# A change to a kernel

A Trainium2 kernel in raw Bass. Each change is traced through the code before it is run; then its result is given, and at the end why.

## The inputs

From the reference program:

~~~python
kernel_name = 'mk_vit_tower_d1_tok_img512_r4_83a207'
~~~

The reference program's inputs, by name, type and shape:

~~~text
x: float32 [64, 3, 112, 112]
L0_tok_W_patch: float32 [768, 128]
L0_tok_b_patch: float32 [128]
L0_tok_pos_embed: float32 [1, 49, 128]
L0_tok_W_coord: float32 [128, 8]
L0_tok_b_coord: float32 [8]
L0_tok_W_spinor: float32 [128, 4]
L0_tok_b_spinor: float32 [4]
L0_tok_W_embed: float32 [8, 128]
L0_tok_b_embed: float32 [128]
L0_tok_ln_gamma: float32 [128]
L0_tok_ln_beta: float32 [128]
L0_tok_W_out: float32 [128, 128]
L0_tok_b_out: float32 [128]
L0_attn_Lambda_re: float32 [128, 64]
L0_attn_Lambda_im: float32 [128, 64]
L0_attn_P: float32 [128, 64, 2]
L0_attn_B: float32 [128, 64, 2]
L0_attn_C: float32 [128, 64, 2]
L0_attn_D: float32 [128]
L0_attn_log_step: float32 [128]
L0_ffn_gate_w: float32 [8, 128]
L0_ffn_gate_b: float32 [8]
L0_ffn_sw1: float32 [2, 512, 128]
L0_ffn_sb1: float32 [2, 512]
L0_ffn_sw2: float32 [2, 128, 512]
L0_ffn_sb2: float32 [2, 128]
L0_ffn_rw1: float32 [8, 512, 128]
L0_ffn_rb1: float32 [8, 512]
L0_ffn_rw2: float32 [8, 128, 512]
L0_ffn_rb2: float32 [8, 128]
~~~

## The kernel

This version passes the check below. Parts that the changes do not touch are left out, as marked.

~~~python
from contextlib import ExitStack
import concourse.bass as bass
from concourse import mybir
F32 = mybir.dt.float32
F32R = mybir.dt.float32r
ALU = mybir.AluOpType
ACT = mybir.ActivationFunctionType
AX = mybir.AxisListType
B, C, IMG, P = 64, 3, 112, 16
NH = IMG // P
L = NH * NH
D = 128
DC, DS = 8, 4
N = 64
F = 512
FO = F // 128
NS, E = 2, 8
NX = NS + E
T = B * L
PAIR = 2 * L
NPAIR = B // 2
GP = 4
GT = GP * PAIR
NG = T // GT
TILES = 4
TI = B // TILES
TR = TI * NH
HR = TR // 2
KT = C * 2
HP = D // 2
CH = HP // TILES
CONV_H = 16
CONVS = D // CONV_H
HB = 4
HALF = HB // 2
W_CONV = NX
W_OUT = 3
LN_EPS = 1e-5
KIND = 8
# ... lines 40 to 42 left out
NV = V_B1 + NX * FO
def tower(nc, x, W_patch, b_patch, pos_embed, W_coord, b_coord, W_spinor, b_spinor, W_embed, b_embed,
# ... lines 45 to 47 left out
    with ctx:
        base = (nc.sbuf_base + 31) // 32 * 32
        end = {}
        def place(name, shape, region, dt=F32):
            size = 4
            for n in shape[1:]:
                size *= n
            at = end[region]
            end[region] = (at + size + 31) // 32 * 32
            return nc.alloc_sbuf_tensor_at(name, shape, dt, offset=at)
        def region(name, start, size):
            end[name] = start
            return start + size
        def sem(name):
            return ctx.enter_context(nc.semaphore(name))
        at = base
        SA, SB_, SC, SH = 4 * F * NX * 4, PAIR * D * 4, 2 * NX * F * 4, NPAIR * D * 4
        region("w", at, SA); at = region("a", at, SA)
        region("y", at, SB_); region("cw", at + 2 * T * 4, 0); region("gt", at + 2 * T * 4 + E * GT * 4, 0); region("b1", at, 0); at = region("b", at, SB_)
        region("su", at, SC); region("cv", at, 0); region("st", at, SC); at = region("g", at, SC)
        at = region("h", at, SH)
        region("o", at, SH); at = region("u", at, SH)
# ... lines 70 to 76 left out
        xnT = [place(f"xnT{i}", [D, GT], "a") for i in range(2)]
        vrows = place("vrows", [NV, D], "su")
        prow = place("prow", [L, D], "su")
        wcrow = place("wcrow", [D, DC], "su")
        wcT = place("wcT", [DC, D], "su")
        we = place("we", [DC, D], "su")
        bccol = place("bccol", [DC, 1], "su")
        gwrow = place("gwrow", [E, D], "su")
        lre = place("lre", [HP, 128], "su")
        lim = place("lim", [HP, 128], "su")
        praw = place("praw", [HP, 128, 2], "su")
        braw = place("braw", [HP, 128, 2], "su")
        craw = place("craw", [HP, 128, 2], "su")
        lsraw = place("lsraw", [HP, 2], "su")
        lsrep = place("lsrep", [HP, 2, N], "su")
        kk = place("kk", [L, D, KIND], "a")
        zeros = place("zeros", [L, D], "su")
        Wp = place("Wp", [128, KT, D], "a")
        wout = place("wout", [D, D], "a")
        wce = place("wce", [D, D], "a")
        assert end["a"] <= end["w"] + SA, (end["a"] - end["w"], SA)
        w1h = place("w1h", [D, NX, F], "w", F32R)
        w1l = place("w1l", [D, NX, F], "w", F32R)
        w2h = place("w2h", [128, NX, FO, D], "w", F32R)
        w2l = place("w2l", [128, NX, FO, D], "w", F32R)
        Tt = place("Tt", [PAIR, HB, PAIR, D // HB], "b")
# ... lines 103 to 107 left out
        lg = place("lg", [PAIR, GP, E], "gt")
        pr = place("pr", [PAIR, GP, E], "gt")
        eq = place("eq", [PAIR, GP, E], "gt")
        rank = place("rank", [PAIR, GP, E], "gt")
        hot = [place(f"hot{i}", [PAIR, GP, E], "gt") for i in range(2)]
        cw = place("cw", [PAIR, GP, E], "gt")
        red = place("red", [PAIR, GP], "gt")
        cwT = place("cwT", [GP * E, PAIR], "gt")
        assert end["gt"] <= end["b"], (end["gt"], end["b"])
        VR = place("VR", [128, HP, 2 * KIND], "b1")
        VQ = place("VQ", [128, HP, 2 * KIND], "b1")
        bT = place("bT", [128, CH, L], "b1")
        dT = place("dT", [128, CH, L], "b1")
        end["kt"] = end["b1"]
        kt = place("kt", [L, 12, D], "kt")
        RT = place("RT", [128, CH, L], "b1")
        QT = place("QT", [128, CH, L], "b1")
        Vr = place("Vr", [128, HP, KIND], "su")
        Vq = place("Vq", [128, HP, KIND], "su")
        prod = place("prod", [128, 14, HP], "su")
        par = place("par", [128, 8, HP], "b1")
        skip = place("skip", [L, D], "b1")
        assert end["b1"] <= end["b"] - SB_ // 2, (end["b1"], end["b"])
        raw1 = place("raw1", [128, NX * FO, D], "st")
        raw2 = place("raw2", [D, NX, F], "st")
        cv = [place(f"cv{i}", [128, 4 * PAIR], "cv") for i in range(2)]
        gf = [place(f"gf{i}", [128, FO, GT], "g") for i in range(2)]
        gh = [place(f"gh{i}", [128, FO, GT], "g", F32R) for i in range(2)]
# ... lines 136 to 142 left out
        wsp = place("wsp", [D, DS], "k")
        brow = place("brow", [1, 2, D], "su")
        bsp = place("bsp", [PAIR, DS], "k")
        gbb = place("gbb", [PAIR, E], "k")
# ... lines 147 to 154 left out
        a1 = place("a1", [128, HP], "k")
        a2 = place("a2", [128, HP], "k")
        eps = place("eps", [PAIR, 2 * GP], "k")
        mhalf = place("mhalf", [PAIR, 2 * GP], "k")
# ... lines 159 to 171 left out
        kpad = nc.dram_tensor("kpad", [HB, 2 * L, D // HB], F32).ap()
        cwd = nc.dram_tensor("cwd", [NG, GP, E, PAIR], F32).ap()
        bank = [ctx.enter_context(nc.psum_tensor(f"bank{i}", [128, 512], F32)) for i in range(8)]
        ld_par, ld_tok, ld_vec, ld_wp = sem("ld_par"), sem("ld_tok"), sem("ld_vec"), sem("ld_wp")
        ld_x = [sem(f"ld_x{c}") for c in range(C)]
        ld_raw, ld_skip, ld_zero, ld_zero0 = sem("ld_raw"), sem("ld_skip"), sem("ld_zero"), sem("ld_zero0")
        ld_toep = [sem(f"ld_toep{i}") for i in range(HB)]
        ld_cw = [sem(f"ld_cw{e}") for e in range(E)]
        st_zero, st_k, st_cw, st_out = sem("st_zero"), sem("st_k"), sem("st_cw"), sem("st_out")
        lsrep_ready, par_T, ls_T, vec_T = sem("lsrep_ready"), sem("par_T"), sem("ls_T"), sem("vec_T")
        wcT_ready, wce_T, tok_const, s2_ready = sem("wcT_ready"), sem("wce_T"), sem("tok_const"), sem("s2_ready")
        zero_ready, v_zeroed, pool_const = sem("zero_ready"), sem("v_zeroed"), sem("pool_const")
        bias_ready = sem("bias_ready")
        b_ready, sq_ready, rec_ready, r_ready, q_ready = (sem(n) for n in ("b_ready", "sq_ready", "rec_ready", "r_ready", "q_ready"))
        cauchy_done, kk_ready, at_ready, k_T, k_ready = (sem(n) for n in ("cauchy_done", "kk_ready", "at_ready", "k_T", "k_ready"))
        tp_done = [sem(f"tp_done{i}") for i in range(2)]
        tp_copied = [sem(f"tp_copied{i}") for i in range(2)]
        x_sorted = [sem(f"x_sorted{c}") for c in range(C)]
        proj_done, xT_ready, a_done, mani_read, xtok_ready, xtok_used, xn_ready = (
            [sem(f"{n}{i}") for i in range(2)] for n in
            ("proj_done", "xT_ready", "a_done", "mani_read", "xtok_ready", "xtok_used", "xn_ready"))
        xnT_done, xnT_ready, wout_done, h_ready, u_ready = (
            [sem(f"{n}{i}") for i in range(2)] for n in
            ("xnT_done", "xnT_ready", "wout_done", "h_ready", "u_ready"))
        stats_ready, rstd_ready = ([sem(f"{n}{i}") for i in range(2)] for n in ("stats_ready", "rstd_ready"))
        w_T, w_hi, w_lo = sem("w_T"), sem("w_hi"), sem("w_lo")
        conv_done, conv_copied, conv_T, conv_read = sem("conv_done"), sem("conv_copied"), sem("conv_T"), sem("conv_read")
        stats2, rstd2, y_ready, y_T, yh_ready, yl_ready = (sem(n) for n in ("stats2", "rstd2", "y_ready", "y_T", "yh_ready", "yl_ready"))
        gate_done, lg_ready, exp_ready, cw_ready, cw_T, cwT_ready = (sem(n) for n in ("gate_done", "lg_ready", "exp_ready", "cw_ready", "cw_T", "cwT_ready"))
        up_done, act_done, split_done, down_done = sem("up_done"), sem("act_done"), sem("split_done"), sem("down_done")
        scaled, added, out_T, out_ready = sem("scaled"), sem("added"), sem("out_T"), sem("out_ready")
        block = ctx.enter_context(nc.Block())
        def weights(i, w1, w2):
            return w1[:, i, :] if i < NX else w2[:, i - NX, :, :].rearrange("p o d -> p (o d)")
        def rows(v):
            return v.unsqueeze(0)
        def conv_weights(i):
            return W_CONV + i * (2 * NX - W_CONV) // CONVS
        def conv_channel(i):
            return (i * CONV_H + D // 2) % D
        def pairs(k, half):
            return bass.ds(2 * GP * k + GP * half, GP)
        @block.sync
        def _(sp_):
            def load_x(k, c):
                src = x[bass.ds(TI * k, TI), c].rearrange("b (p i) w -> b p (i w)", p=NH)
                sp_.dma_start(Xc[c][:, :], src).then_inc(ld_x[c], 16)
            def load(dst, src, s):
                sp_.dma_start(dst, src).then_inc(s, 16)
            for c in range(C):
                load_x(0, c)
# ... lines 223 to 233 left out
            load(gbb[:, :], rows(gate_b).broadcast_to([PAIR, E]), ld_tok)
            sp_.wait_ge(zero_ready, 1)
            sp_.dma_start(kpad[:, L:2 * L, :].rearrange("b l d -> l b d"),
                          zeros[:, :].rearrange("l (b d) -> l b d", b=HB)).then_inc(st_zero, 16)
# ... lines 238 to 244 left out
            for dst, src in ((raw1[:, 0:NS * FO, :], sw1), (raw1[:, NS * FO:NX * FO, :], rw1)):
                sp_.dma_start(dst, src.rearrange("e (o p) d -> p (e o) d", p=128)).then_inc(ld_raw, 16)
            for dst, src in ((raw2[:, 0:NS, :], sw2), (raw2[:, NS:NX, :], rw2)):
                sp_.dma_start(dst, src.rearrange("e d f -> d e f")).then_inc(ld_raw, 16)
            sp_.wait_ge(st_zero, 16)
            def zero_block(b, lo, hi, s):
                src = kpad[lo:hi, L:2 * L, :].rearrange("b l h -> b (l h)").unsqueeze(0).broadcast_to([L, hi - lo, L * D // HB])
                dst = Tt[b * L:(b + 1) * L, lo:hi, b * L:(b + 1) * L, :].rearrange("m b l h -> m b (l h)")
                sp_.dma_start(dst, src).then_inc(s, 16)
            def toeplitz(block):
                for b in range(2):
                    src = bass.AP(kpad.tensor, block * 2 * L * (D // HB), [[D // HB, L], [1, L * D // HB]])
                    dst = Tt[b * L:(b + 1) * L, block, (1 - b) * L:(2 - b) * L, :].rearrange("m l h -> m (l h)")
                    sp_.dma_start(dst, src).then_inc(ld_toep[block], 16)
            zero_block(0, HALF, HB, ld_zero)
            sp_.wait_ge(cauchy_done, TILES)
            zero_block(1, 0, HB, ld_zero)
            sp_.wait_ge(k_ready, 1)
            sp_.dma_start(kpad[:, 0:L, :].rearrange("b l d -> l b d"), ksb[:, :].rearrange("l (b d) -> l b d", b=HB)).then_inc(st_k, 16)
            sp_.wait_ge(st_k, 16)
# ... lines 265 to 269 left out
            def routing(c, first):
                sp_.wait_ge(cwT_ready, c + 1)
                sp_.dma_start(cwd[bass.ds(c, 1)].rearrange("c g e t -> (c g e) t"), cwT[:, :]).then_inc(st_cw, 16)
                sp_.wait_ge(st_cw, 16 * (c + 1))
                for e in range(E):
                    if not first:
                        sp_.wait_ge(scaled, 9 * (c - 1) + e + 2)
                    src = cwd[bass.ds(c, 1), :, e, :].broadcast_to([128, GP, PAIR])
                    sp_.dma_start(cwb[:, e, :].rearrange("p (g t) -> p g t", g=GP), src).then_inc(ld_cw[e], 16)
            def store(c):
                sp_.wait_ge(out_ready, c + 1)
                dst = out.rearrange("b l d -> (b l) d")[bass.ds(GT * c, GT), :].rearrange("(p i) d -> i p d", p=GP)
                sp_.dma_start(dst, osb[:, :, :]).then_inc(st_out, 16)
            routing(0, True)
            with sp_.Fori(1, NG) as c:
# ... lines 285 to 287 left out
            sp_.wait_ge(st_out, 16 * NG)
        @block.gpsimd
        def _(pool):
            def load(dst, src):
                pool.dma_start(dst, src).then_inc(ld_vec, 16)
            load(prow[:, :], pos_embed[0])
            for at, src in ((V_BPATCH, rows(b_patch)), (V_GAMMA, rows(ln_gamma)), (V_BETA, rows(ln_beta)), (V_RB2, rb2),
                            (V_SB2, sb2), (V_B1, sb1.rearrange("e (o p) -> (e o) p", p=128)),
                            (V_B1 + NS * FO, rb1.rearrange("e (o p) -> (e o) p", p=128))):
                load(vrows[at:at + src.shape[0], :], src)
            load(wcrow[:, :], W_coord)
            load(gwrow[:, :], gate_w)
            load(we[:, :], W_embed)
            load(bccol[:, :], b_coord.unsqueeze(1))
            nc.gpsimd.memset(skip[:, :], 0.0)
            nc.gpsimd.memset(zeros[:, :], 0.0).then_inc(zero_ready, 1)
            nc.gpsimd.memset(VR[:, :, :], 0.0)
            nc.gpsimd.memset(VQ[:, :, :], 0.0).then_inc(v_zeroed, 1)
            for e in range(E):
                nc.gpsimd.memset(rev[:, e:e + 1], float(E - e))
            nc.gpsimd.memset(none[:, :], 0.0)
            nc.gpsimd.memset(eps[:, :], LN_EPS)
            nc.gpsimd.memset(mhalf[:, :], -0.5).then_inc(pool_const, 1)
            pool.wait_ge(pool_const, 1)
            def inv_std(i, n):
                nc.gpsimd.tensor_tensor(rstd[i][:, 0:n], mv[i][:, 0:n, 1], eps[:, 0:n], ALU.add)
                pool.drain()
                return nc.gpsimd.tensor_tensor(rstd[i][:, 0:n], rstd[i][:, 0:n], mhalf[:, 0:n], ALU.pow)
            for k in range(TILES + 1):
                if k < TILES:
                    pool.wait_ge(rec_ready, k + 1)
                    pool.wait_ge(cauchy_done, k)
                    nc.gpsimd.tensor_tensor(QT[:, :, :], dT[:, :, :], bT[:, :, :], ALU.mult).then_inc(q_ready, 1)
                if k >= 1:
                    pool.wait_ge(stats_ready[1], k)
                    inv_std(1, 2 * GP).then_inc(rstd_ready[1], 1)
                if k < TILES:
                    pool.wait_ge(stats_ready[0], k + 1)
                    inv_std(0, 2 * GP).then_inc(rstd_ready[0], 1)
            def second_norm(c, first):
                pool.wait_ge(stats2, c + 1)
                if not first:
                    pool.wait_ge(y_ready, c)
                inv_std(0, GP)
                pool.drain()
                nc.gpsimd.tensor_tensor(shift[:, :], mv[0][:, 0:GP, 0], rstd[0][:, 0:GP], ALU.mult)
                pool.drain()
                nc.gpsimd.tensor_tensor(shift[:, :], none[:, :], shift[:, :], ALU.subtract).then_inc(rstd2, 1)
            def add_experts(c):
                for e in range(E):
                    pool.wait_ge(scaled, 9 * c + e + 2)
                    nc.gpsimd.tensor_tensor(acc[:, :], acc[:, :], tmp[e % 2][:, :], ALU.add).then_inc(added, 1)
                    pool.drain()
            second_norm(0, True)
            with pool.Fori(0, NG - 1) as c:
                second_norm(c + 1, False)
                add_experts(c)
            add_experts(NG - 1)
        @block.scalar
        def _(act):
            act.dma_start(ident[:, :], c_ident).then_inc(ld_par, 16)
            for dst, src in ((praw, P_), (braw, B_), (craw, C_)):
                act.dma_start(dst[:, :, :], src.rearrange("(a b) n t -> a (b n) t", b=2)).then_inc(ld_par, 16)
            for dst, src in ((lre, Lambda_re), (lim, Lambda_im)):
                act.dma_start(dst[:, :], src.rearrange("(a b) n -> a (b n)", b=2)).then_inc(ld_par, 16)
            def copy_patches(k, t):
                for i, (lo, hi) in enumerate(((0, 4), (4, NH))):
                    act.wait_ge(tp_done[i], KT * k + t + 1)
                    nc.scalar.copy(patchT[:, t, lo:hi, :].rearrange("p w r -> p (w r)"),
                                   bank[i][:, 0:(hi - lo) * TR]).then_inc(tp_copied[i], 1)
            def sort_pixels(k, c):
                act.wait_ge(ld_x[c], 16 * (k + 1))
                nc.scalar.copy(Xr[c][:, :, :, :].rearrange("r w i j -> r i w j"),
                               Xc[c][:, :].rearrange("r (i w j) -> r i w j", i=P, w=NH)).then_inc(x_sorted[c], 1)
            def back(k):
                for half in range(2):
                    act.wait_ge(xnT_done[half], k + 1)
                    nc.scalar.activation(xnT[half][:, :], bank[7 - half][:, 0:GT], ACT.Identity, scale=vcol[:, V_GAMMA:V_GAMMA + 1],
                                         bias=vcol[:, V_BETA:V_BETA + 1]).then_inc(xnT_ready[half], 1)
            def back_out(k):
                for half in range(2):
                    act.wait_ge(wout_done[half], k + 1)
                    nc.scalar.copy(h[:, pairs(k, half), :].rearrange("p g d -> p (g d)"), bank[4 + half][0:PAIR, :]).then_inc(h_ready[half], 1)
            def tile(k, first, more):
                for t in range(KT):
                    copy_patches(k, t)
                    if t == 1:
                        act.wait_ge(b_ready, k + 1)
                        nc.scalar.activation(dT[:, :, :], bT[:, :, :], ACT.Square).then_inc(sq_ready, 1)
                    if t == 3 and not first:
                        back(k - 1)
                    if t == 5 and not first:
                        back_out(k - 1)
                    if t % 2 == 1 and more:
                        sort_pixels(k + 1, t // 2)
                for half in range(2):
                    act.wait_ge(a_done[half], k + 1)
                    nc.scalar.copy(xtok[half][:, :, :].rearrange("p g d -> p (g d)"), bank[6 - 4 * half][0:PAIR, :]).then_inc(xtok_ready[half], 1)
                act.wait_ge(cauchy_done, k + 1)
                nc.scalar.copy(kk[:, bass.ds(2 * CH * k, 2 * CH), :].rearrange("p c v -> p (c v)"),
                               bank[3][0:L, 0:2 * CH * KIND]).then_inc(kk_ready, 1)
            for c in range(C):
                sort_pixels(0, c)
            act.wait_ge(ls_T, 1)
            nc.scalar.activation(s2[:, :], bank[4][:, 0:HP], ACT.Exp, scale=-1.0).then_inc(s2_ready, 1)
            tile(0, True, True)
            with act.Fori(1, TILES - 1) as k:
                tile(k, False, True)
            tile(TILES - 1, False, False)
            def high_weights(lo, hi):
                for i in range(lo, hi):
                    act.wait_ge(w_T, i + 1)
                    nc.scalar.copy(weights(i, w1h, w2h), bank[i % 3][:, :]).then_inc(w_hi, 1)
            high_weights(0, W_OUT)
            back(TILES - 1)
            back_out(TILES - 1)
            act.wait_ge(k_T, 1)
            nc.scalar.copy(ksb[:, :], bank[3][0:L, 384:512]).then_inc(k_ready, 1)
            high_weights(W_OUT, W_CONV)
            act.wait_ge(u_ready[0], TILES)
            act.wait_ge(u_ready[1], TILES)
            for i in range(CONVS):
                act.wait_ge(conv_done, i + 1)
                if i >= 2:
                    act.wait_ge(conv_T, i - 1)
                nc.scalar.copy(cv[i % 2][:, :].rearrange("p (s t) -> p s t", s=4),
                               bank[3 + 4 * (i % 2)][:, 0:4 * PAIR].rearrange("p (s t) -> p s t", s=4)[:, :, ::-1]).then_inc(conv_copied, 1)
                high_weights(conv_weights(i), conv_weights(i + 1))
            def norm(c, first):
                act.wait_ge(rstd2, c + 1)
                for g in range(GP):
                    last = nc.scalar.activation(yt[:, g, :], h[:, GP * c + g, :], ACT.Identity,
                                                scale=rstd[0][:, g:g + 1], bias=shift[:, g:g + 1])
                last.then_inc(y_ready, 1)
            def high_y(c, first):
                act.wait_ge(y_T, c + 1)
                if not first:
                    act.wait_ge(gate_done, c)
                    act.wait_ge(yl_ready, c)
                nc.scalar.copy(y32[:, :], bank[7][:, 0:GT])
                nc.scalar.copy(yh[:, bass.ds(GT * c, GT)], bank[7][:, 0:GT]).then_inc(yh_ready, 1)
            def exps(c):
                act.wait_ge(lg_ready, c + 1)
                nc.scalar.activation(pr[:, :, :], lg[:, :, :], ACT.Exp).then_inc(exp_ready, 1)
            def chunk(c, first, last):
                for e in range(NX):
# ... lines 434 to 439 left out
                    for o in range(FO):
                        act.wait_ge(up_done, FO * NX * c + FO * e + o + 1)
                        if o == 0 and not (first and e < 2):
                            act.wait_ge(split_done, 2 * (NX * c + e - 1))
                        b1 = vcol[:, V_B1 + FO * e + o:V_B1 + FO * e + o + 1]
                        gelu = nc.scalar.activation(gf[e % 2][:, o, :], bank[o][:, 0:GT], ACT.Gelu, bias=b1)
# ... lines 446 to 456 left out
        def _(dve):
            V = nc.vector
            dve.wait_ge(ld_par, 16 * 7)
            V.tensor_copy(lsrep[:, :, :], lsraw[:, :].unsqueeze(2).broadcast_to([HP, 2, N])).then_inc(lsrep_ready, 1)
            dve.wait_ge(par_T, 1)
            V.tensor_copy(par[:, :, :].rearrange("p a b -> p (a b)"), bank[7][:, :])
# ... lines 463 to 467 left out
            def over_l(v, k):
                return v[:, bass.ds(CH * k, CH)].unsqueeze(2).broadcast_to([128, CH, L])
            def cauchy_b(k):
                if not isinstance(k, int) or k > 0:
                    dve.wait_ge(q_ready, k)
                V.tensor_tensor(bT[:, :, :], over_l(s2, k), tan2[:, :].unsqueeze(1).broadcast_to([128, CH, L]), ALU.mult)
                dve.drain()
                V.tensor_tensor(bT[:, :, :], bT[:, :, :], over_l(par[:, 7, :], k), ALU.subtract).then_inc(b_ready, 1)
            def cauchy_r(k, first):
                dve.wait_ge(sq_ready, k + 1)
                V.tensor_tensor(dT[:, :, :], dT[:, :, :], over_l(a2, k), ALU.add)
                dve.drain()
                V.reciprocal(dT[:, :, :], dT[:, :, :]).then_inc(rec_ready, 1)
                dve.drain()
                if not first:
                    dve.wait_ge(cauchy_done, k)
                V.tensor_tensor(RT[:, :, :], dT[:, :, :], over_l(a1, k), ALU.mult).then_inc(r_ready, 1)
            def token_stats(i, at, src):
                for g in range(GP):
                    V.bn_stats(st[i][:, at + g, :], src(g))
                dve.drain()
                for g in range(GP):
                    last = V.bn_aggr(mv[i][:, at + g, :], st[i][:, at + g, :])
                return last
            def evacuate_x(k, half, first):
                dve.wait_ge(proj_done[half], k + 1)
                if not first:
                    dve.wait_ge(a_done[half], k)
                V.tensor_tensor(xT[half][:, :].rearrange("p (b h w) -> p b h w", b=HR // NH, h=NH),
                                bank[2 + half][:, 0:GT].rearrange("p (w b h) -> p b h w", w=NH, h=NH),
                                posb[:, :].rearrange("p (h w) -> p h w", h=NH).unsqueeze(1).broadcast_to([D, HR // NH, NH, NH]),
                                ALU.add).then_inc(xT_ready[half], 1)
            def spinors(k):
                dve.wait_ge(a_done[1], k + 1)
                V.tensor_tensor(sp[:, :, :], bank[7][0:PAIR, GT:GT + 2 * GP * DS].rearrange("p (g s) -> p g s", s=DS),
                                bsp[:, :].unsqueeze(1).broadcast_to([PAIR, 2 * GP, DS]), ALU.add)
                dve.drain()
                V.tensor_tensor(sp[:, :, :], sp[:, :, :], sp[:, :, :], ALU.mult)
                dve.drain()
                V.tensor_reduce(k0[:, :], sp[:, :, :], AX.X, ALU.add)
                dve.drain()
# ... lines 509 to 518 left out
            def first_norm(k):
                dve.wait_ge(rstd_ready[0], k + 1)
                for half in range(2):
                    for g in range(GP):
                        n = GP * half + g
                        last = V.tensor_scalar(xe[half][:, g, :], xe[half][:, g, :], mv[0][:, n, 0:1], rstd[0][:, n:n + 1],
                                               ALU.subtract, ALU.mult)
                    last.then_inc(xn_ready[half], 1)
            def output_stats(k):
                for half in range(2):
                    dve.wait_ge(h_ready[half], k + 1)
                    last = token_stats(1, GP * half, lambda g: h[:, 2 * GP * k + GP * half + g, :])
                last.then_inc(stats_ready[1], 1)
            def conv_input(k):
                dve.wait_ge(rstd_ready[1], k + 1)
                for half in range(2):
                    for g in range(GP):
                        n = GP * half + g
                        p = 2 * GP * k + n
                        last = V.tensor_scalar(u[:, p, :], h[:, p, :], mv[1][:, n, 0:1], rstd[1][:, n:n + 1], ALU.subtract, ALU.mult)
                    last.then_inc(u_ready[half], 1)
            def at_roots():
                dve.wait_ge(kk_ready, TILES)
                r00, i00, r01, i01, r10, i10, r11, i11 = (kk[:, :, i] for i in range(KIND))
                t = [kt[:, i, :] for i in range(12)]
                def tt(o, a, b, op):
                    V.tensor_tensor(t[o], a, b, op)
# ... lines 546 to 561 left out
                tt(10, t[0], t[1], ALU.subtract)
                V.tensor_tensor(t[11], t[2], t[3], ALU.add).then_inc(at_ready, 1)
            def low_weights(lo, hi):
                for i in range(lo, hi):
                    dve.wait_ge(w_hi, i + 1)
                    V.tensor_tensor(weights(i, w1l, w2l), bank[i % 3][:, :], weights(i, w1h, w2h).bitcast(F32),
                                    ALU.subtract).then_inc(w_lo, 1)
            def tile(k, first, more):
                if not first:
                    first_norm(k - 1)
                    cauchy_r(k, first)
                if not first:
                    output_stats(k - 1)
                for half in range(2):
                    evacuate_x(k, half, first)
                spinors(k)
                for half in range(2):
                    enhance(k, half)
                if more:
                    cauchy_b(k + 1)
                if not first:
                    conv_input(k - 1)
                if not more:
                    first_norm(k)
                    at_roots()
                    low_weights(0, 1)
                dve.drain()
# ... lines 589 to 594 left out
            for i, (p, q) in enumerate(products):
                V.tensor_tensor(prod[:, i, :], p, q, ALU.mult)
            V.memset(Vr[:, :, KIND - 1], 0.0)
            dve.drain()
            for i in range(7):
                V.tensor_tensor(Vr[:, :, i], prod[:, 2 * i, :], prod[:, 2 * i + 1, :], ALU.subtract if i in (1, 3, 5) else ALU.add)
            dve.drain()
            cauchy_r(0, True)
            V.tensor_copy(Vq[:, :, 0:KIND:2], Vr[:, :, 1:KIND:2])
            V.tensor_scalar(Vq[:, :, 1:KIND:2], Vr[:, :, 0:KIND:2], -1.0, None, ALU.mult)
            dve.drain()
            dve.wait_ge(v_zeroed, 1)
            for b in range(2):
                rows_ = slice(64 * b, 64 * b + 64)
                V.tensor_copy(VR[rows_, :, KIND * b:KIND * (b + 1)], Vr[rows_, :, :])
                V.tensor_copy(VQ[rows_, :, KIND * b:KIND * (b + 1)], Vq[rows_, :, :])
            dve.wait_ge(vec_T, 1)
            dve.wait_ge(ld_vec, 16 * 12)
            V.tensor_copy(vcol[:, :], bank[5][:, 0:NV])
            V.tensor_copy(wcT[:, :], bank[5][0:DC, 128:256])
            V.tensor_copy(gwT[:, :], bank[5][:, 256:256 + E]).then_inc(wcT_ready, 1)
            dve.drain()
            V.tensor_scalar(posb[:, :], bank[5][:, 64:64 + L], vcol[:, V_BPATCH:V_BPATCH + 1], None, ALU.add)
            V.tensor_tensor(sb2s[:, :], vcol[:, V_SB2:V_SB2 + 1], vcol[:, V_SB2 + 1:V_SB2 + 2], ALU.add)
            dve.wait_ge(wce_T, 1)
# ... lines 620 to 625 left out
            V.tensor_tensor(blo[:, :, :], brow[:, :, :], bhi[:, :, :].bitcast(F32), ALU.subtract).then_inc(bias_ready, 1)
            dve.wait_ge(pool_const, 1)
            dve.drain()
            tile(0, True, True)
            with dve.Fori(1, TILES - 1) as k:
                tile(k, False, True)
            tile(TILES - 1, False, False)
            output_stats(TILES - 1)
            low_weights(1, 4)
            conv_input(TILES - 1)
            low_weights(4, W_CONV)
            for i in range(CONVS):
# ... lines 638 to 643 left out
            def second_stats(c, first):
                if not first:
                    dve.wait_ge(y_ready, c)
                token_stats(0, 0, lambda g: h[:, GP * c + g, :]).then_inc(stats2, 1)
            def low_y(c):
                dve.wait_ge(yh_ready, c + 1)
                span = bass.ds(GT * c, GT)
                V.tensor_tensor(yl[:, span], y32[:, :], yh[:, span].bitcast(F32), ALU.subtract).then_inc(yl_ready, 1)
# ... lines 652 to 662 left out
            def wide(v):
                return v[:, :].unsqueeze(2).broadcast_to([PAIR, GP, E])
            def gate_logits(c):
                dve.wait_ge(gate_done, c + 1)
                V.tensor_tensor(lg[:, :, :], bank[7][0:PAIR, 0:GP * E].rearrange("p (g e) -> p g e", e=E),
                                gbb[:, :].unsqueeze(1).broadcast_to([PAIR, GP, E]), ALU.add)
                dve.drain()
                V.tensor_reduce(red[:, :], lg[:, :, :], AX.X, ALU.max)
                dve.drain()
                V.tensor_tensor(lg[:, :, :], lg[:, :, :], wide(red), ALU.subtract).then_inc(lg_ready, 1)
            def rank_highest(src):
                V.tensor_reduce(red[:, :], src[:, :, :], AX.X, ALU.max)
                dve.drain()
                V.tensor_tensor(eq[:, :, :], src[:, :, :], wide(red), ALU.is_equal)
                dve.drain()
                V.tensor_tensor(rank[:, :, :], eq[:, :, :], rev[:, :].unsqueeze(1).broadcast_to([PAIR, GP, E]), ALU.mult)
                dve.drain()
            def pick_first(n):
                V.tensor_reduce(red[:, :], rank[:, :, :], AX.X, ALU.max)
                dve.drain()
                V.tensor_tensor(hot[n][:, :, :], rank[:, :, :], wide(red), ALU.is_equal)
                dve.drain()
            def gate_probs(c):
                dve.wait_ge(exp_ready, c + 1)
                V.tensor_reduce(red[:, :], pr[:, :, :], AX.X, ALU.add)
                dve.drain()
                V.reciprocal(red[:, :], red[:, :])
                dve.drain()
                V.tensor_tensor(pr[:, :, :], pr[:, :, :], wide(red), ALU.mult)
                dve.drain()
                rank_highest(pr)
            def gate_second():
                pick_first(0)
                V.scalar_tensor_tensor(lg[:, :, :], hot[0][:, :, :], -2.0, pr[:, :, :], ALU.mult, ALU.add)
                dve.drain()
                rank_highest(lg)
            def gate_weights():
                pick_first(1)
                V.tensor_tensor(eq[:, :, :], hot[0][:, :, :], hot[1][:, :, :], ALU.add)
                dve.drain()
                V.tensor_tensor(cw[:, :, :], eq[:, :, :], pr[:, :, :], ALU.mult).then_inc(cw_ready, 1)
            def gate_rows(c, first):
                dve.wait_ge(cw_T, c + 1)
                if not first:
                    dve.wait_ge(st_cw, 16 * c)
                V.tensor_copy(cwT[:, :], bank[7][0:GP * E, 0:PAIR]).then_inc(cwT_ready, 1)
            def combine(c, unit, first):
                src = bank[4 + unit % 3][:, 0:GT]
                dve.wait_ge(down_done, NX * c + unit + 2)
                if unit == 0:
                    if not first:
                        dve.wait_ge(out_T, c)
                    V.tensor_scalar(acc[:, :], src, sb2s[:, 0:1], None, ALU.add).then_inc(scaled, 1)
                    return
                e = unit - 1
# ... lines 718 to 720 left out
                V.scalar_tensor_tensor(tmp[e % 2][:, :], src, vcol[:, V_RB2 + e:V_RB2 + e + 1], cwb[:, e, :],
                                       ALU.add, ALU.mult).then_inc(scaled, 1)
            def output(c, first):
                dve.wait_ge(out_T, c + 1)
                if not first:
                    dve.wait_ge(st_out, 16 * c)
                V.tensor_tensor(osb[:, :, :], bank[7][0:PAIR, :].rearrange("p (g d) -> p g d", g=GP),
                                h[:, bass.ds(GP * c, GP), :], ALU.add).then_inc(out_ready, 1)
            def chunk(c, first, second, last):
                for e in range(NX):
# ... lines 731 to 769 left out
        def _(pe):
            MM, TP = nc.tensor.matmul, nc.tensor.transpose
            def to_columns(dst, src):
                rows_ = src.shape[0]
                return TP(dst, src, ident[0:rows_, 0:rows_])
            pe.wait_ge(ld_par, 16 * 7)
            for i, src in enumerate((praw[:, :, 0], praw[:, :, 1], braw[:, :, 0], braw[:, :, 1], craw[:, :, 0], craw[:, :, 1],
                                     lre[:, :], lim[:, :])):
                last = to_columns(bank[7][:, i * HP:(i + 1) * HP], src)
            last.then_inc(par_T, 1)
            pe.wait_ge(lsrep_ready, 1)
            to_columns(bank[4][:, 0:HP], lsrep[:, :, :].rearrange("p b n -> p (b n)")).then_inc(ls_T, 1)
            def transpose_patches(k, t, first):
                c, top = t // 2, t % 2
                if top == 0:
                    pe.wait_ge(x_sorted[c], k + 1)
                src = Xr[c][:, :, top * 8:top * 8 + 8, :].rearrange("r w i j -> r w (i j)")
                for i, (lo, hi) in enumerate(((0, 4), (4, NH))):
                    if not (first and t == 0):
                        pe.wait_ge(tp_copied[i], KT * k + t)
                    for w in range(lo, hi):
                        last = to_columns(bank[i][:, (w - lo) * TR:(w - lo + 1) * TR], src[:, w, :])
                    last.then_inc(tp_done[i], 1)
            def project(k, t, first):
                for i in range(2):
                    pe.wait_ge(tp_copied[i], KT * k + t + 1)
                if t == 0 and not first:
                    pe.wait_ge(xtok_ready[1], k)
                    pe.wait_ge(kk_ready, k)
                for half in range(2):
                    last = MM(bank[2 + half][:, 0:GT], Wp[:, t, :], patchT[:, t, :, half * HR:(half + 1) * HR],
                              start=t == 0, stop=t == KT - 1)
                    if t == KT - 1:
                        last.then_inc(proj_done[half], 1)
            def add_bias(dst, i):
                for n, part in enumerate((bhi, blo)):
                    MM(dst[0:PAIR, :], ones[:, :], part[:, i, :].unsqueeze(1).broadcast_to([1, GP, D]), start=n == 0, stop=False)
            def embed(k, half, first):
                pe.wait_ge(xT_ready[half], k + 1)
# ... lines 809 to 812 left out
                for g in range(GP):
                    tok = xT[half][:, g * PAIR:(g + 1) * PAIR]
                    MM(bank[4 + half][0:PAIR, g * D:(g + 1) * D], tok, wce[:, :], start=False, stop=g == GP - 1)
                    at = GT + DS * (GP * half + g)
                    MM(bank[7][0:PAIR, at:at + DS], tok, wsp[:, :], start=True, stop=True)
                    last = TP(bank[6 - 4 * half][0:PAIR, g * D:(g + 1) * D], tok, ident[:, :])
                last.then_inc(a_done[half], 1)
            def cauchy(k):
                pe.wait_ge(r_ready, k + 1)
                pe.wait_ge(q_ready, k + 1)
                for i in range(CH):
                    dst = bank[3][0:L, i * 2 * KIND:(i + 1) * 2 * KIND]
                    p = CH * k + i
                    MM(dst, RT[:, i, :], VR[:, p, :], start=True, stop=False)
                    last = MM(dst, QT[:, i, :], VQ[:, p, :], start=False, stop=True)
                last.then_inc(cauchy_done, 1)
            def transpose_norm(k, half):
                pe.wait_ge(xn_ready[half], k + 1)
                if half == 1:
                    pe.wait_ge(xtok_ready[0], k + 1)
                for g in range(GP):
                    last = to_columns(bank[7 - half][:, g * PAIR:(g + 1) * PAIR], xe[half][:, g, :])
                last.then_inc(xnT_done[half], 1)
            def project_out(k, half):
                pe.wait_ge(xnT_ready[half], k + 1)
                pe.wait_ge(xtok_used[half], k + 1)
                add_bias(bank[4 + half], 1)
                for g in range(GP):
                    last = MM(bank[4 + half][0:PAIR, g * D:(g + 1) * D], xnT[half][:, g * PAIR:(g + 1) * PAIR], wout[:, :],
                              start=False, stop=g == GP - 1)
                last.then_inc(wout_done[half], 1)
            def tile(k, first):
                for t in range(KT):
                    transpose_patches(k, t, first)
                    if t == 0 and first:
                        pe.wait_ge(ld_wp, 16)
                    if t >= 1:
                        project(k, t - 1, first)
                    if t == 3 and first:
                        pe.wait_ge(ld_vec, 16 * 12)
                        to_columns(bank[5][:, 0:NV], vrows[:, :])
                        to_columns(bank[5][:, 64:64 + L], prow[:, :])
                        to_columns(bank[5][0:DC, 128:256], wcrow[:, :])
                        to_columns(bank[5][:, 256:256 + E], gwrow[:, :]).then_inc(vec_T, 1)
                    if t == 3 and not first:
                        for half in range(2):
                            transpose_norm(k - 1, half)
                    if t == 5 and not first:
                        for half in range(2):
                            project_out(k - 1, half)
                project(k, KT - 1, first)
                if first:
                    pe.wait_ge(wcT_ready, 1)
                    MM(bank[6][:, 0:D], wcT[:, :], we[:, :], start=True, stop=True)
                    MM(bank[6][0:1, D:2 * D], bccol[:, :], we[:, :], start=True, stop=True).then_inc(wce_T, 1)
                    pe.wait_ge(tok_const, 1)
                    pe.wait_ge(bias_ready, 1)
                for half in range(2):
                    embed(k, half, first)
                cauchy(k)
            tile(0, True)
            with pe.Fori(1, TILES) as k:
                tile(k, False)
            def transpose_weights(lo, hi):
                for i in range(lo, hi):
                    if i >= 3:
                        pe.wait_ge(w_lo, i - 2)
                    for o in range(FO):
                        src = raw1[:, i * FO + o, :] if i < NX else raw2[:, i - NX, o * 128:(o + 1) * 128]
                        last = to_columns(bank[i % 3][:, o * 128:(o + 1) * 128], src)
                    last.then_inc(w_T, 1)
            def convolve(i):
# ... lines 885 to 891 left out
                for c in range(CONV_H):
                    slot, quarter = c // 4, c % 4
                    last = MM(bank[3 + 4 * (i % 2)][quarter * NPAIR:(quarter + 1) * NPAIR, slot * PAIR:(slot + 1) * PAIR],
                              u[:, :, conv_channel(i) + c], Tt[:, block, :, at + c], start=True, stop=True,
                              tile_position=(0, quarter * NPAIR))
                last.then_inc(conv_done, 1)
            def transpose_conv(i):
                pe.wait_ge(conv_copied, i + 1)
                if i >= 3:
                    pe.wait_ge(conv_read, i - 2)
                for slot in range(4):
                    last = to_columns(bank[4 + i % 3][0:PAIR, slot * 128:(slot + 1) * 128], cv[i % 2][:, slot * PAIR:(slot + 1) * PAIR])
                last.then_inc(conv_T, 1)
            pe.wait_ge(ld_raw, 64)
            pe.wait_ge(xtok_ready[1], TILES)
            transpose_weights(0, W_OUT)
            for half in range(2):
                transpose_norm(TILES - 1, half)
            for half in range(2):
                project_out(TILES - 1, half)
            pe.wait_ge(ld_skip, 16)
            pe.wait_ge(at_ready, 1)
            MM(bank[3][0:L, 384:512], dft[:, 0:L], kt[:, 10, :], start=True, stop=False)
            MM(bank[3][0:L, 384:512], dft[:, L:2 * L], kt[:, 11, :], start=False, stop=False)
            MM(bank[3][0:L, 384:512], ident[0:L, 0:L], skip[:, :], start=False, stop=True).then_inc(k_T, 1)
            transpose_weights(W_OUT, W_CONV)
            pe.wait_ge(ld_zero, 32)
            for half in range(2):
                pe.wait_ge(u_ready[half], TILES)
                pe.wait_ge(h_ready[half], TILES)
                pe.wait_ge(xnT_ready[half], TILES)
            for i in range(CONVS):
                convolve(i)
# ... lines 925 to 928 left out
            def transpose_y(c, first):
                pe.wait_ge(y_ready, c + 1)
                if first:
                    pe.wait_ge(conv_read, CONVS)
                for g in range(GP):
                    last = to_columns(bank[7][:, g * PAIR:(g + 1) * PAIR], yt[:, g, :])
                last.then_inc(y_T, 1)
            def gate(c):
                pe.wait_ge(yh_ready, c + 1)
                for g in range(GP):
                    last = MM(bank[7][0:PAIR, g * E:(g + 1) * E], y32[:, g * PAIR:(g + 1) * PAIR], gwT[:, :], start=True, stop=True)
                last.then_inc(gate_done, 1)
            def transpose_cw(c):
                pe.wait_ge(cw_ready, c + 1)
                to_columns(bank[7][0:GP * E, 0:PAIR], cw[:, :, :].rearrange("p g e -> p (g e)")).then_inc(cw_T, 1)
            def three(dst, hi_w, lo_w, hi_x, lo_x, start, stop):
                MM(dst, hi_w, hi_x, start=start, stop=False)
                MM(dst, hi_w, lo_x, start=False, stop=False)
                return MM(dst, lo_w, hi_x, start=False, stop=stop)
            def up(c, e, first):
                tok = bass.ds(GT * c, GT)
                for o in range(FO):
                    if not (first and e == 0):
                        pe.wait_ge(act_done, FO * (NX * c + e - 1) + o + 1)
                    blk = slice(o * 128, (o + 1) * 128)
                    three(bank[o][:, 0:GT], w1h[:, e, blk], w1l[:, e, blk], yh[:, tok], yl[:, tok], True, True).then_inc(up_done, 1)
# ... lines 955 to 964 left out
            def output(c, last):
                pe.wait_ge(added, E * (c + 1))
                if not last:
                    pe.wait_ge(cwT_ready, c + 2)
                for g in range(GP):
                    last = TP(bank[7][0:PAIR, g * D:(g + 1) * D], acc[:, g * PAIR:(g + 1) * PAIR], ident[:, :])
                last.then_inc(out_T, 1)
# ... lines 972 to 1001 left out
_INS = ["x", "L0_tok_W_patch", "L0_tok_b_patch", "L0_tok_pos_embed", "L0_tok_W_coord", "L0_tok_b_coord",
# ... lines 1003 to 1007 left out
def kernel(**inputs):
# ... lines 1009 to 1026 left out
    for name, a in arrays.items():
        args.append(nc.dram_tensor(name, a.shape, _mybir.dt.from_np(a.dtype), kind="ExternalInput").ap())
    args.append(nc.dram_tensor("out", (B, L, D), _mybir.dt.float32, kind="ExternalOutput").ap())
# ... lines 1030 to 1033 left out
~~~

## The check

Each version is built for the chip and then run in the instruction-level simulator with its race detector on. The run must end, and the outputs must be finite and agree with the reference within bounds. A version can fail by a data race, a semaphore race, a deadlock, NaN or inf, wrong values, a read of memory that it has not written, or a refusal by the build. The simulator fills memory that was never written with NaN and refuses most reads of bytes that still belong to an earlier tile.

## Change 1, to the kernel above

~~~diff
--- before.py
+++ after.py
@@ -90,6 +90,7 @@
         lsraw = place("lsraw", [HP, 2], "su")
         lsrep = place("lsrep", [HP, 2, N], "su")
         kk = place("kk", [L, D, KIND], "a")
+        kf = place("kf", [128, CH // 4 * L], "a")
         zeros = place("zeros", [L, D], "su")
         Wp = place("Wp", [128, KT, D], "a")
         wout = place("wout", [D, D], "a")
@@ -114,16 +115,16 @@
         red = place("red", [PAIR, GP], "gt")
         cwT = place("cwT", [GP * E, PAIR], "gt")
         assert end["gt"] <= end["b"], (end["gt"], end["b"])
-        VR = place("VR", [128, HP, 2 * KIND], "b1")
-        VQ = place("VQ", [128, HP, 2 * KIND], "b1")
+        Vr = place("Vr", [128, HP, KIND], "b1")
+        Vq = place("Vq", [128, HP, KIND], "b1")
+        VR = place("VR", [128, CH, 2 * KIND], "b1")
+        VQ = place("VQ", [128, CH, 2 * KIND], "b1")
         bT = place("bT", [128, CH, L], "b1")
         dT = place("dT", [128, CH, L], "b1")
         end["kt"] = end["b1"]
         kt = place("kt", [L, 12, D], "kt")
         RT = place("RT", [128, CH, L], "b1")
         QT = place("QT", [128, CH, L], "b1")
-        Vr = place("Vr", [128, HP, KIND], "su")
-        Vq = place("Vq", [128, HP, KIND], "su")
         prod = place("prod", [128, 14, HP], "su")
         par = place("par", [128, 8, HP], "b1")
         skip = place("skip", [L, D], "b1")
@@ -180,10 +181,11 @@
         st_zero, st_k, st_cw, st_out = sem("st_zero"), sem("st_k"), sem("st_cw"), sem("st_out")
         lsrep_ready, par_T, ls_T, vec_T = sem("lsrep_ready"), sem("par_T"), sem("ls_T"), sem("vec_T")
         wcT_ready, wce_T, tok_const, s2_ready = sem("wcT_ready"), sem("wce_T"), sem("tok_const"), sem("s2_ready")
-        zero_ready, v_zeroed, pool_const = sem("zero_ready"), sem("v_zeroed"), sem("pool_const")
+        zero_ready, coef_ready, pool_const = sem("zero_ready"), sem("coef_ready"), sem("pool_const")
         bias_ready = sem("bias_ready")
         b_ready, sq_ready, rec_ready, r_ready, q_ready = (sem(n) for n in ("b_ready", "sq_ready", "rec_ready", "r_ready", "q_ready"))
-        cauchy_done, kk_ready, at_ready, k_T, k_ready = (sem(n) for n in ("cauchy_done", "kk_ready", "at_ready", "k_T", "k_ready"))
+        cauchy_done, kf_ready, kf_T, kk_ready, at_ready, k_T, k_ready = (sem(n) for n in (
+            "cauchy_done", "kf_ready", "kf_T", "kk_ready", "at_ready", "k_T", "k_ready"))
         tp_done = [sem(f"tp_done{i}") for i in range(2)]
         tp_copied = [sem(f"tp_copied{i}") for i in range(2)]
         x_sorted = [sem(f"x_sorted{c}") for c in range(C)]
@@ -302,7 +304,7 @@
             nc.gpsimd.memset(skip[:, :], 0.0)
             nc.gpsimd.memset(zeros[:, :], 0.0).then_inc(zero_ready, 1)
             nc.gpsimd.memset(VR[:, :, :], 0.0)
-            nc.gpsimd.memset(VQ[:, :, :], 0.0).then_inc(v_zeroed, 1)
+            nc.gpsimd.memset(VQ[:, :, :], 0.0)
             for e in range(E):
                 nc.gpsimd.memset(rev[:, e:e + 1], float(E - e))
             nc.gpsimd.memset(none[:, :], 0.0)
@@ -315,8 +317,16 @@
                 return nc.gpsimd.tensor_tensor(rstd[i][:, 0:n], rstd[i][:, 0:n], mhalf[:, 0:n], ALU.pow)
             for k in range(TILES + 1):
                 if k < TILES:
+                    if k == 0:
+                        pool.wait_ge(coef_ready, 1)
+                    else:
+                        pool.wait_ge(cauchy_done, k)
+                    for b in range(2):
+                        part, cols, turn = slice(64 * b, 64 * b + 64), slice(KIND * b, KIND * (b + 1)), slice(CH * k, CH * (k + 1))
+                        nc.gpsimd.tensor_copy(VR[part, :, cols], Vr[part, turn, :])
+                        nc.gpsimd.tensor_copy(VQ[part, :, cols], Vq[part, turn, :])
+                        pool.drain()
                     pool.wait_ge(rec_ready, k + 1)
-                    pool.wait_ge(cauchy_done, k)
                     nc.gpsimd.tensor_tensor(QT[:, :, :], dT[:, :, :], bT[:, :, :], ALU.mult).then_inc(q_ready, 1)
                 if k >= 1:
                     pool.wait_ge(stats_ready[1], k)
@@ -355,6 +365,10 @@
                     act.wait_ge(tp_done[i], KT * k + t + 1)
                     nc.scalar.copy(patchT[:, t, lo:hi, :].rearrange("p w r -> p (w r)"),
                                    bank[i][:, 0:(hi - lo) * TR]).then_inc(tp_copied[i], 1)
+            def keep_sums(k):
+                act.wait_ge(kf_T, k + 1)
+                nc.scalar.copy(kk[:, bass.ds(2 * CH * k, 2 * CH), :].rearrange("p (c two) v -> p c (two v)", two=2),
+                               bank[3][0:L, :].rearrange("p (c v) -> p c v", v=32)[:, :, 0:2 * KIND]).then_inc(kk_ready, 1)
             def sort_pixels(k, c):
                 act.wait_ge(ld_x[c], 16 * (k + 1))
                 nc.scalar.copy(Xr[c][:, :, :, :].rearrange("r w i j -> r i w j"),
@@ -371,6 +385,8 @@
             def tile(k, first, more):
                 for t in range(KT):
                     copy_patches(k, t)
+                    if t == 0 and not first:
+                        keep_sums(k - 1)
                     if t == 1:
                         act.wait_ge(b_ready, k + 1)
                         nc.scalar.activation(dT[:, :, :], bT[:, :, :], ACT.Square).then_inc(sq_ready, 1)
@@ -384,8 +400,9 @@
                     act.wait_ge(a_done[half], k + 1)
                     nc.scalar.copy(xtok[half][:, :, :].rearrange("p g d -> p (g d)"), bank[6 - 4 * half][0:PAIR, :]).then_inc(xtok_ready[half], 1)
                 act.wait_ge(cauchy_done, k + 1)
-                nc.scalar.copy(kk[:, bass.ds(2 * CH * k, 2 * CH), :].rearrange("p c v -> p (c v)"),
-                               bank[3][0:L, 0:2 * CH * KIND]).then_inc(kk_ready, 1)
+                if not first:
+                    act.wait_ge(kf_T, k)
+                nc.scalar.copy(kf[:, :], bank[3][:, 0:CH // 4 * L]).then_inc(kf_ready, 1)
             for c in range(C):
                 sort_pixels(0, c)
             act.wait_ge(ls_T, 1)
@@ -398,6 +415,7 @@
                 for i in range(lo, hi):
                     act.wait_ge(w_T, i + 1)
                     nc.scalar.copy(weights(i, w1h, w2h), bank[i % 3][:, :]).then_inc(w_hi, 1)
+            keep_sums(TILES - 1)
             high_weights(0, W_OUT)
             back(TILES - 1)
             back_out(TILES - 1)
@@ -601,13 +619,7 @@
             dve.drain()
             cauchy_r(0, True)
             V.tensor_copy(Vq[:, :, 0:KIND:2], Vr[:, :, 1:KIND:2])
-            V.tensor_scalar(Vq[:, :, 1:KIND:2], Vr[:, :, 0:KIND:2], -1.0, None, ALU.mult)
-            dve.drain()
-            dve.wait_ge(v_zeroed, 1)
-            for b in range(2):
-                rows_ = slice(64 * b, 64 * b + 64)
-                V.tensor_copy(VR[rows_, :, KIND * b:KIND * (b + 1)], Vr[rows_, :, :])
-                V.tensor_copy(VQ[rows_, :, KIND * b:KIND * (b + 1)], Vq[rows_, :, :])
+            V.tensor_scalar(Vq[:, :, 1:KIND:2], Vr[:, :, 0:KIND:2], -1.0, None, ALU.mult).then_inc(coef_ready, 1)
             dve.wait_ge(vec_T, 1)
             dve.wait_ge(ld_vec, 16 * 12)
             V.tensor_copy(vcol[:, :], bank[5][:, 0:NV])
@@ -787,6 +799,8 @@
                 for i, (lo, hi) in enumerate(((0, 4), (4, NH))):
                     if not (first and t == 0):
                         pe.wait_ge(tp_copied[i], KT * k + t)
+                    if t == 0 and i == 1 and not first:
+                        pe.wait_ge(kf_ready, k)
                     for w in range(lo, hi):
                         last = to_columns(bank[i][:, (w - lo) * TR:(w - lo + 1) * TR], src[:, w, :])
                     last.then_inc(tp_done[i], 1)
@@ -821,11 +835,15 @@
                 pe.wait_ge(r_ready, k + 1)
                 pe.wait_ge(q_ready, k + 1)
                 for i in range(CH):
-                    dst = bank[3][0:L, i * 2 * KIND:(i + 1) * 2 * KIND]
-                    p = CH * k + i
-                    MM(dst, RT[:, i, :], VR[:, p, :], start=True, stop=False)
-                    last = MM(dst, QT[:, i, :], VQ[:, p, :], start=False, stop=True)
+                    group, quarter = i // 4, i % 4
+                    dst = bank[3][32 * quarter:32 * quarter + 2 * KIND, group * L:(group + 1) * L]
+                    MM(dst, VR[:, i, :], RT[:, i, :], start=True, stop=False, tile_position=(0, 32 * quarter))
+                    last = MM(dst, VQ[:, i, :], QT[:, i, :], start=False, stop=True, tile_position=(0, 32 * quarter))
                 last.then_inc(cauchy_done, 1)
+            def transpose_sums(k):
+                for group in range(CH // 4):
+                    last = to_columns(bank[3][0:L, group * 128:(group + 1) * 128], kf[:, group * L:(group + 1) * L])
+                last.then_inc(kf_T, 1)
             def transpose_norm(k, half):
                 pe.wait_ge(xn_ready[half], k + 1)
                 if half == 1:
@@ -846,6 +864,8 @@
                     transpose_patches(k, t, first)
                     if t == 0 and first:
                         pe.wait_ge(ld_wp, 16)
+                    if t == 0 and not first:
+                        transpose_sums(k - 1)
                     if t >= 1:
                         project(k, t - 1, first)
                     if t == 3 and first:
@@ -902,6 +922,8 @@
                 for slot in range(4):
                     last = to_columns(bank[4 + i % 3][0:PAIR, slot * 128:(slot + 1) * 128], cv[i % 2][:, slot * PAIR:(slot + 1) * PAIR])
                 last.then_inc(conv_T, 1)
+            pe.wait_ge(kf_ready, TILES)
+            transpose_sums(TILES - 1)
             pe.wait_ge(ld_raw, 64)
             pe.wait_ge(xtok_ready[1], TILES)
             transpose_weights(0, W_OUT)
~~~

### Trace

**Step 1. The hunks.**
- `kf` `[128, 196]` is added in region "a" after `kk`.
- `Vr`/`Vq` move from "su" to "b1". `VR`/`VQ` shrink from `HP`=64 to `CH`=16 slots.
- `v_zeroed` becomes `coef_ready`; `kf_ready` and `kf_T` are new.
- Pool: the `VQ` memset loses its increment. Each of the 4 turns copies `Vr`/`Vq` slices into `VR`/`VQ`, and `cauchy_done` is waited for earlier.
- ACT: `keep_sums` is new. The end of a tile copies `bank[3]` to `kf` instead of `kk`.
- DVE: the block copies, one drain and the `v_zeroed` wait go; the odd `Vq` op increments `coef_ready`.
- PE: a `kf_ready` wait in `transpose_patches`, swapped operands with `tile_position` in `cauchy`, `transpose_sums`, and a call after the tiles.

**Step 2. Space.** L=49, PAIR=98, GT=392, CH=16, TILES=4. In "b1" the old `VR`+`VQ` took 8192 bytes. The new four take 2048+2048+1024+1024 = 6144, so the region shrinks. `kt` (6144 bytes) still starts where `RT` starts and lies over `RT`+`QT` (6272). "su" loses 4096 bytes, and `prod` and `brow` slide down inside what `raw1` later covers. "a" grows by 800 bytes against `assert end["a"] <= end["w"] + SA`; the placements in lines 70 to 76 are left out, so that total cannot be formed.

**Step 3. Does anything overwrite `Vr`/`Vq` now that they live until turn 3?** "b1" starts at Tt's start and stays below SB_/2 = 25088 bytes. `zero_block(0, HALF, HB, ld_zero)` writes blocks 2 and 3, from byte 2·98·32·4 = 25088 upward, so it misses them. `zero_block(1, 0, HB, ld_zero)` does hit them, on partitions 49..97, but follows `sp_.wait_ge(cauchy_done, TILES)`. The fourth `cauchy_done` follows `q_ready` 4, which the pool raises after the last copies and `pool.drain()`. In "su" the raw loads could have overwritten them; in "b1" they cannot.

**Step 4. Is `Vr`/`Vq` complete when the pool reads?** `Vr` is written, then `dve.drain()`, then `cauchy_r(0, True)`, the even `Vq` copy, and the odd `Vq` op with `.then_inc(coef_ready, 1)`. The even copy has no increment of its own. The Trainium skill's VectorE page has the next op start only once the pipe empties after an op, and its PSUM page calls the VectorE queue strict FIFO, so the later increment covers the earlier write. The even and odd ops write disjoint columns and both read drained `Vr`. The removed drain guarded the removed block copies; the next DVE ops write `vcol`, `wcT` and `gwT` and do not touch `Vq`.

**Step 5. `VR`/`VQ` on the pool.** The memsets precede `pool.wait_ge(pool_const, 1)`, whose increment sits on a later pool op. Could one Q7 core run ahead of another's memset? The GPSIMD page warns about reading partitions another core wrote. Here copy and memset pair partition by partition: `VR[part, :, cols]` with `part` 0..63 or 64..127, source on the same partitions, so each core meets only its own bytes. The shapes are `[64,16,8]` on both sides. b=0 fills columns 0..7 on partitions 0..63, b=1 fills 8..15 on 64..127; the other quarters stay zero from the memset.

Turn k=0 waits for `coef_ready` 1. Turn k=1 waits for `cauchy_done` 1 before overwriting what PE read, and turn 3 for 3. Copies are drained before the `QT` op, whose `q_ready` PE awaits. The earlier wait also still precedes the `QT` overwrite.

**Step 6. `cauchy` on PE.** For i=0: `dst = bank[3][0:16, 0:49]`, stationary `VR[:, 0, :]` `[128,16]`, moving `RT[:, 0, :]` `[128,49]`, output `[16,49]`; legal. For i=7: group 1, quarter 3, partitions 96..111, columns 49..97. For i=15: columns 147..195. The start partition matches the column tile, as the TensorE page demands.

Does `start=True` of one i damage another? It clears bits over the bank and the quadrant, not data. Each quadrant sees its own start and accumulate back to back; an earlier group in that quadrant has finished. Column tiles may share a bank, per the PSUM page, and the row tile is always 0. Matmuls complete in program order, so the increment on i=15 covers all. The bank's former reader, `evacuate_x`, is ordered by the `xT_ready` wait in `embed`.

**Step 7. Rows 16..31 of each quadrant are not written by `cauchy`, yet `kf` takes all 128.** `nc.scalar.copy(kf[:, :], bank[3][:, 0:CH // 4 * L])` reads columns 0..195. Who wrote the odd half-quadrants? `project` with half=1: `MM(bank[2 + half][:, 0:GT], Wp[:, t, :], ...)`, 128 partitions by 392 columns, every tile before `cauchy`, tile 0 included. The bytes are finite projection values; the PSUM page says clearing bits leaves data readable. So they are neither NaN nor unwritten.

**Step 8. Transposing back.** Group g: `kf[:, 49g:49g+49]` goes to `bank[3][0:49, 128g:128g+128]`, four groups filling 512 columns, with the identity at 128×128. Channel slot i = 4g+q lands at column 32i, sixteen useful values and sixteen leftovers. `keep_sums` views the 512 columns as 16×32 and takes `0:2 * KIND`. The destination `kk[:, 32k:32k+32, :]` grouped as `c (two v)` is 16×16, with row 32k+2i+b, value v. The old layout put the same 16i+8b+v in the same place. The leftovers are dropped.

**Step 9. Counts and cycles, tile 0 to 1.** ACT ends tile 0: `cauchy_done` 1, kf copy, `kf_ready` 1. PE in tile 1: `transpose_patches(1,0)` does bank 0, waits for `kf_ready` 1, does bank 1, then `transpose_sums(0)`, `kf_T` 1. ACT in tile 1: `copy_patches(1,0)`, then `keep_sums(0)` on `kf_T` 1, raising `kk_ready` 1. PE runs `transpose_patches(1,1)` on `tp_copied` 7, which precedes `keep_sums`; `project(1,0)` then waits for `kk_ready` 1 before overwriting bank 3. No cycle. ACT's tile-1 `kf` overwrite waits for `kf_T` ≥ 1. Tile 2 repeats with 2.

**Step 10. The tail.** PE waits for `kf_ready` 4, then `transpose_sums(3)`. ACT runs `keep_sums(TILES - 1)` before `high_weights`, so `kk_ready` reaches 4, and DVE's `at_roots`, already waiting for it, goes on. PE never needs `at_roots` before that point: `transpose_weights(0, 3)` has no `w_lo` wait, and `first_norm(k)` precedes `at_roots`. The later `bank[3][0:L, 384:512]` matmul now falls inside what `keep_sums` reads; `pe.wait_ge(at_ready, 1)` closes it through `kk_ready` 4. The body of `at_roots` is partly left out, but its first wait is printed.

**Step 11. `kf` against the weights.** Region "a" shares bytes with "w". The first ten weights (`W_CONV`) fill only `w1h` and `w1l`, bytes 0..40959. `kf` is placed behind the omitted image buffers, whose shapes (three `Xc`, three `Xr`, each about 7168 bytes) put it above 43000, in the w2 area. That area is written in the convolution phase, after `k_ready`, hence after `kf_T` 4.

**Step 12. Weighing.** No fault stands. The riskiest access is the full-height read of `bank[3]` into `kf`, closed by `project` writing all 128 partitions and 392 columns first. What remains uncertain is the "a" assertion with its unseen placements, and a 16-column stationary in a 32-column tile. The forecast is that the check is passed.

Verdict before the run: it passes the check (chance of passing: 83 in 100).

### Result

The version passed the check.

## Why change 1 passed

A near version failed with a data race:

~~~text
RaceCondition: Serialization hazard (Pool instruction with Q7 core 0 reading SBUF partitions 64-79 then Pool instruction with Q7 core 4 reading SBUF partitions 64-79): the earlier instruction is Pool instruction #35 and engine Pool is only synchronized with Pool instructions through #31 when the current instruction issues; two Q7 cores both reading, or both writing, the same 16 SBUF partitions at the same time can corrupt data and hang the Pool engine (seen on trn2 hardware). Make the Pool engine wait for the earlier instruction's completion before it issues the current one.
Earlier instruction:
[cut]
~~~

From that version to this one:

~~~diff
--- before.py
+++ after.py
@@ -326,4 +326,5 @@
                         nc.gpsimd.tensor_copy(VR[part, :, cols], Vr[part, turn, :])
                         nc.gpsimd.tensor_copy(VQ[part, :, cols], Vq[part, turn, :])
+                        pool.drain()
                     pool.wait_ge(rec_ready, k + 1)
                     nc.gpsimd.tensor_tensor(QT[:, :, :], dT[:, :, :], bT[:, :, :], ALU.mult).then_inc(q_ready, 1)
~~~

The easiest place to break is the new Pool work on half the partitions. The b=1 copies start at partition 64, and Q7 cores are counted from an operand's start partition, so core 0 serves 64-79. The `QT` `tensor_tensor` starts at partition 0, so core 4 serves 64-79.

The line that keeps them apart is `pool.drain()` inside `for b in range(2)`, the only line the near version lacks. The message names core 0 then core 4 reading 64-79, with the earlier instruction #35 and synchronization only through #31. #35 is likely the last of the four turn-0 copies, and the later one likely the `QT` multiply. `rec_ready` reports DVE work, so it did not order the copies. The rule, from the message, is that two cores must not both read, or both write, the same 16 partitions at once.

The b=0 drain likely matters too: without it, `inv_std`, which covers 98 partitions from start 0, could still be running when the next turn's b=1 copies issue (not run alone). The `VR`/`VQ` memsets are separated from the first copies by `pool.wait_ge(pool_const, 1)`, likely the synchronization through #31.

The trace in hindsight. Step 5 decided it by noting "Copies are drained before the `QT` op", but for `q_ready`, not for the core hazard.

Step 5 is false in "each core meets only its own bytes": for b=1, core 0 handles 64-79, which core 4 of the memset wrote. The `pool_const` wait separates them.

Step 4 is false in "the next op start only once the pipe empties": the VectorE page adds that an op not held starts earlier, and that DRAIN is no visibility fence. The simulator accepted the single `coef_ready` increment; the chip stays open.

Step 3 is false in "does hit them". By the printed placements `Vr` and `Vq` are the first 4096 bytes of "b1". `zero_block(1, 0, HB, ld_zero)` writes only rows 49..97 of each 12544-byte block of `Tt`, so its first byte is 6272. It misses them without the `cauchy_done` wait, and the conclusion stands.

Step 11 placed `kf` using left-out image buffers. The pass settles, for the build and simulator, the "a" assertion and the 16-column stationary.

To carry over. When a change adds Pool compute instructions starting at a nonzero partition, recount Q7 cores from each start and check for a drain or completion wait between them and Pool instructions that touch the same partitions from another start.
